# A change to a kernel

A Trainium2 kernel in Tile. Each change is traced through the code before it is run; then its result is given, and at the end why.

## The inputs

From the reference program:

~~~python
kernel_name = 'mk_adaln_d1_jaxref_r4_bb4f68'
~~~

The reference program's inputs, by name, type and shape:

~~~text
L0_attn_x: float32 [8, 2048, 256]
L0_attn_Wq: float32 [256, 1024]
L0_attn_Wk: float32 [256, 1024]
L0_attn_Wv: float32 [256, 1024]
L0_attn_Wo: float32 [1024, 256]
L0_attn_Wa: float32 [256, 16]
L0_attn_ba: float32 [16]
L0_ffn_gate_W: float32 [256, 8]
L0_ffn_gate_b: float32 [8]
L0_ffn_expert_W: float32 [8, 256, 256]
L0_ffn_expert_b: float32 [8, 256]
L0_c: float32 [8, 256]
L0_wmod: float32 [256, 1536]
~~~

## The kernel

This version passes the check below.

~~~python
from contextlib import ExitStack
import concourse.bass as bass
import concourse.tile as tile
from concourse import mybir
from concourse.masks import make_identity
from concourse._compat import with_exitstack
F32 = mybir.dt.float32
AF = mybir.ActivationFunctionType
ALU = mybir.AluOpType
AX = mybir.AxisListType
P = 128
C = 128
G = 2
GT = G * C
DH = 64
LN_EPS = 1e-5
ATTN_EPS = 1e-6
DECAY_SHIFT = 2.0
W_MIN = 0.1
SCORE_MIN = 1e-4
TOP_K = 2
@with_exitstack
def adaln_block_kernel(
    ctx: ExitStack,
    tc: tile.TileContext,
    x: bass.AP,
    wq: bass.AP,
    wk: bass.AP,
    wv: bass.AP,
    wo: bass.AP,
    wa: bass.AP,
    ba: bass.AP,
    gate_w: bass.AP,
    gate_b: bass.AP,
    expert_w: bass.AP,
    expert_b: bass.AP,
    c: bass.AP,
    wmod: bass.AP,
    out: bass.AP,
):
    nc = tc.nc
    B, N, D = x.shape
    F = wq.shape[1]
    H = F // DH
    NP = H // 2
    KD = D // P
    E = gate_w.shape[1]
    NG = N // GT
    cpool = ctx.enter_context(tc.tile_pool(name="cpool", bufs=1))
    psum = ctx.enter_context(tc.tile_pool(name="psum", bufs=2, space=bass.MemoryType.PSUM))
    dram = ctx.enter_context(tc.tile_pool(name="dram", bufs=3, space=bass.MemoryType.DRAM))
    def mm_tile(name):
        return psum.tile([P, 512], F32, tag="mm", name=name, bufs=3)
    def sm_tile(name):
        return psum.tile([P, 4, C], F32, tag="sm", name=name, bufs=2)
    def sc_tile(name):
        return psum.tile([P, 4, C], F32, tag="sc", name=name, bufs=3)
    nc.scalar.preload_act_table_set("natural_log_exp_and_others")
    ident = cpool.tile([P, P], F32, tag="ident", name="ident")
    make_identity(nc, ident)
    ones = cpool.tile([P, P], F32, tag="ones", name="ones")
    nc.gpsimd.memset(ones, 1.0)
    sel = cpool.tile([P, 2, 32], F32, tag="sel", name="sel")
    nc.gpsimd.memset(sel, 0.0)
    for u in range(2):
        for q in range(2):
            nc.gpsimd.memset(sel[q * DH : (q + 1) * DH, u, 2 * q + u : 2 * q + u + 1], 1.0)
    firsts = cpool.tile([P, G, E], F32, tag="firsts", name="firsts")
    for e in range(E):
        nc.vector.memset(firsts[:, :, e : e + 1], float(E - e))
    c_sb = cpool.tile([B, D], F32, tag="c_sb", name="c_sb")
    nc.sync.dma_start(out=c_sb, in_=c)
    wgate_sb = cpool.tile([P, KD, 2, D], F32, tag="wgate_sb", name="wgate_sb")
    wmod_v = wmod.rearrange("(k p) (n s d) -> p k n s d", p=P, n=2, d=D)
    for k in range(KD):
        nc.scalar.dma_start(out=wgate_sb[:, k], in_=wmod_v[:, k, :, 2, :])
    def weights(ap, cols, name, eng):
        t = cpool.tile([P, ap.shape[0] // P, cols], F32, tag=name, name=name)
        eng.dma_start(out=t, in_=ap.rearrange("(k p) f -> p k f", p=P))
        return t
    silu = cpool.tile([B, D], F32, tag="silu", name="silu")
    nc.vector.tensor_scalar(silu, c_sb, -80.0, None, ALU.max)
    nc.scalar.activation(silu, silu, AF.Exp, scale=-1.0)
    nc.vector.tensor_scalar(silu, silu, 1.0, None, ALU.add)
    nc.vector.reciprocal(silu, silu)
    nc.vector.tensor_mul(silu, silu, c_sb)
    pt = mm_tile("pt_silu")
    for k in range(KD):
        nc.tensor.transpose(pt[:, k * B : (k + 1) * B], silu[:, k * P : (k + 1) * P], ident[:B, :B])
    siluT = cpool.tile([P, KD, B], F32, tag="siluT", name="siluT")
    nc.vector.tensor_copy(siluT.rearrange("p k b -> p (k b)"), pt[:, : KD * B])
    modT = {}
    with tc.tile_pool(name="early", bufs=1) as early:
        wmod_sb = early.tile([P, KD, 4, D], F32, tag="wmod_sb", name="wmod_sb")
        for n in range(2):
            for k in range(KD):
                nc.scalar.dma_start(
                    out=wmod_sb[:, k, 2 * n : 2 * n + 2, :], in_=wmod_v[:, k, n, 0:2, :]
                )
        pm = mm_tile("pm_mod")
        for n, which in enumerate((0, 1, 3, 4)):
            t = cpool.tile([P, KD, B], F32, tag=f"modT{which}", name=f"modT{which}")
            modT[which] = t
            for half in range(KD):
                col = (n * KD + half) * B
                for k in range(KD):
                    nc.tensor.matmul(
                        pm[:, col : col + B],
                        wmod_sb[:, k, n, half * P : (half + 1) * P],
                        siluT[:, k, :],
                        start=(k == 0),
                        stop=(k == KD - 1),
                    )
            nc.vector.tensor_scalar(
                t.rearrange("p k b -> p (k b)"),
                pm[:, n * KD * B : (n + 1) * KD * B],
                float(n % 2),
                None,
                ALU.add,
            )
    wk2 = ctx.enter_context(tc.tile_pool(name="wk2", bufs=2))
    def load_x(b, g):
        xt = wk2.tile([P, G, D], F32, tag="xt", name=f"xt_{b}_{g}", bufs=4)
        nc.sync.dma_start(
            out=xt, in_=x[b, g * GT : (g + 1) * GT, :].rearrange("(c p) d -> p c d", p=P)
        )
        return xt
    wa_raw = weights(wa, H, "wa_raw", nc.scalar)
    wa_sb = cpool.tile([P, KD, 32], F32, tag="wa_sb", name="wa_sb")
    nc.gpsimd.memset(wa_sb, 0.0)
    bias_a = cpool.tile([G * 32, 1], F32, tag="bias_a", name="bias_a")
    nc.gpsimd.memset(bias_a, 0.0)
    for k in range(KD):
        nc.vector.tensor_copy(
            wa_sb[:, k, :H].rearrange("p (q j) -> p q j", q=2),
            wa_raw[:, k, :].rearrange("p (j q) -> p q j", q=2),
        )
    for r in range(2 * G):
        row = (r // 2) * 32 + (r % 2) * NP
        nc.sync.dma_start(
            out=bias_a[row : row + NP, :],
            in_=ba.rearrange("(j q o) -> q j o", q=2, o=1)[r % 2],
        )
    wq_sb = weights(wq, F, "wq_sb", nc.sync)
    wk_sb = weights(wk, F, "wk_sb", nc.scalar)
    wv_sb = weights(wv, F, "wv_sb", nc.sync)
    wo_sb = weights(wo, D, "wo_sb", nc.scalar)
    gate_sb = weights(gate_w, E, "gate_sb", nc.scalar)
    gateb_sb = cpool.tile([P, E], F32, tag="gateb_sb", name="gateb_sb")
    nc.sync.dma_start(out=gateb_sb, in_=gate_b.partition_broadcast(P))
    ew_sb = cpool.tile([P, KD, E, D], F32, tag="ew_sb", name="ew_sb")
    for k in range(KD):
        (nc.sync, nc.scalar)[k % 2].dma_start(
            out=ew_sb[:, k], in_=expert_w[:, k * P : (k + 1) * P, :].rearrange("e p f -> p e f")
        )
    eb_sb = cpool.tile([E, D], F32, tag="eb_sb", name="eb_sb")
    nc.sync.dma_start(out=eb_sb, in_=expert_b)
    nc.vector.tensor_scalar(bias_a, bias_a, DECAY_SHIFT, None, ALU.add)
    def gates(b):
        col = wk2.tile([P, KD, P], F32, tag="gcol", name=f"gcol_{b}", bufs=1)
        nc.gpsimd.tensor_copy(col, siluT[:, :, b : b + 1].to_broadcast([P, KD, P]))
        pg = mm_tile(f"pg_{b}")
        for n in range(2):
            for k in range(KD):
                nc.tensor.matmul(
                    pg[:, n * D : (n + 1) * D],
                    col[:, k, :],
                    wgate_sb[:, k, n, :],
                    start=(k == 0),
                    stop=(k == KD - 1),
                )
        sign = wk2.tile([P, 2 * D], F32, tag="low", name=f"gsign_{b}")
        nc.vector.tensor_scalar(sign, pg, 0.0, 2.0, ALU.is_ge, ALU.mult)
        ab = wk2.tile([P, 2 * D], F32, tag="low", name=f"gabs_{b}")
        nc.scalar.activation(ab, pg, AF.Abs)
        nc.vector.tensor_scalar(ab, ab, 0.25, None, ALU.max)
        gt = wk2.tile([P, 2 * D], F32, tag="gt", name=f"gt_{b}", bufs=2)
        nc.vector.scalar_tensor_tensor(gt, sign, 1.0, ab, ALU.subtract, ALU.mult)
        nc.vector.tensor_scalar(gt[:, D:], gt[:, D:], 1.0 / TOP_K, None, ALU.mult)
        return gt.rearrange("p (n d) -> p n d", n=2)
    def norm_stats(sides, tag):
        k = len(sides)
        mv = wk2.tile([P, 2 * G, 2], F32, tag="mv", name=f"mv_{tag}")
        for i, xt in enumerate(sides):
            for ch in range(G):
                st = wk2.tile([P, 6], F32, tag="st", name=f"st_{tag}_{i}_{ch}", bufs=4)
                nc.vector.bn_stats(st, xt[:, ch, :])
                nc.vector.bn_aggr(mv[:, i * G + ch, :], st)
        v = wk2.tile([P, 2 * G], F32, tag="lnv", name=f"lnv_{tag}")
        y = wk2.tile([P, 2 * G], F32, tag="lny", name=f"lny_{tag}")
        n = k * G
        nc.vector.tensor_scalar(v[:, :n], mv[:, :n, 1], LN_EPS, None, ALU.add)
        nc.scalar.activation(y[:, :n], v[:, :n], AF.Ln)
        nc.scalar.activation(y[:, :n], y[:, :n], AF.Exp, scale=-0.5)
        return sides, mv, v, y, n
    def norm_rows(stats, tag):
        sides, mv, v, y, n = stats
        t = wk2.tile([P, 2 * G], F32, tag="lnt", name=f"lnt_{tag}")
        nc.vector.tensor_mul(t[:, :n], v[:, :n], y[:, :n])
        nc.vector.tensor_mul(t[:, :n], t[:, :n], y[:, :n])
        nc.vector.tensor_scalar(t[:, :n], t[:, :n], -0.5, 1.5, ALU.mult, ALU.add)
        nc.vector.tensor_mul(y[:, :n], y[:, :n], t[:, :n])
        rows = []
        for i, xt in enumerate(sides):
            rows.append([])
            for ch in range(G):
                r = wk2.tile([P, D], F32, tag="lnn", name=f"lnn_{tag}_{i}_{ch}", bufs=4)
                at = i * G + ch
                nc.vector.tensor_scalar(
                    r, xt[:, ch, :], mv[:, at, 0:1], y[:, at : at + 1], ALU.subtract, ALU.mult
                )
                rows[-1].append(r)
        return rows
    def modulated(rows, b, shift, scale, tag):
        pn = mm_tile(f"pn_{tag}")
        for ch in range(G):
            for half in range(KD):
                nc.tensor.transpose(
                    pn[:, half * GT + ch * C : half * GT + (ch + 1) * C],
                    rows[ch][:, half * P : (half + 1) * P],
                    ident,
                )
        hT = wk2.tile([P, KD, GT], F32, tag=f"hT{shift}", name=f"hT_{tag}")
        for half in range(KD):
            nc.scalar.activation(
                hT[:, half, :],
                pn[:, half * GT : (half + 1) * GT],
                AF.Identity,
                bias=modT[shift][:, half, b : b + 1],
                scale=modT[scale][:, half, b : b + 1],
            )
        return hT
    def project(hT, nm, tag):
        w = wq_sb if nm == "q" else wk_sb
        r = wk2.tile([P, NP, GT], F32, tag=f"{nm}T", name=f"{nm}T_{tag}")
        yield r
        for jj in range(0, NP, 2):
            pp = mm_tile(f"p{nm}_{tag}_{jj}")
            for j in range(2):
                for k in range(KD):
                    nc.tensor.matmul(
                        pp[:, j * GT : (j + 1) * GT],
                        w[:, k, (jj + j) * P : (jj + j + 1) * P],
                        hT[:, k, :],
                        start=(k == 0),
                        stop=(k == KD - 1),
                    )
            low = wk2.tile([P, 2 * GT], F32, tag="low", name=f"low{nm}_{tag}_{jj}", bufs=2)
            high = r[:, jj : jj + 2, :].rearrange("p j t -> p (j t)")
            nc.scalar.activation(low, pp, AF.Relu, scale=-1.0)
            nc.scalar.activation(low, low, AF.Exp, scale=-1.0)
            nc.vector.scalar_tensor_tensor(high, pp, 0.0, low, ALU.max, ALU.add)
            yield
    R2 = G * 32
    def decays(hT, tag):
        pa = mm_tile(f"pa_{tag}")
        for k in range(KD):
            for ch in range(G):
                nc.tensor.matmul(
                    pa[ch * 32 : (ch + 1) * 32, :C],
                    wa_sb[:, k, :],
                    hT[:, k, ch * C : (ch + 1) * C],
                    start=(k == 0),
                    stop=(k == KD - 1),
                )
        y = wk2.tile([R2, C], F32, tag="ay", name=f"ay_{tag}", bufs=1)
        nc.vector.tensor_scalar(y, pa[:R2, :C], bias_a, 0.0, ALU.add, ALU.min)
        e = wk2.tile([R2, C], F32, tag="ae", name=f"ae_{tag}", bufs=1)
        nc.scalar.activation(e, pa[:R2, :C], AF.Abs, bias=bias_a)
        nc.scalar.activation(e, e, AF.Exp, scale=-1.0)
        nc.scalar.activation(e, e, AF.Ln, bias=1.0)
        nc.vector.tensor_sub(e, e, y)
        le = wk2.tile([R2, 2, C], F32, tag="le", name=f"le_{tag}", bufs=2)
        nc.vector.tensor_tensor_scan(le[:, 0, :], ones[:R2, :C], e, 0.0, ALU.mult, ALU.add)
        nc.scalar.activation(le[:, 1, :], le[:, 0, :], AF.Exp, scale=-1.0)
        led = dram.tile([2, R2, C], F32, tag="led", name=f"led_{tag}")
        nc.sync.dma_start(out=led.rearrange("n r t -> r n t"), in_=le)
        left = wk2.tile([R2, C], F32, tag="left", name=f"left_{tag}", bufs=1)
        nc.vector.tensor_scalar(left, le[:, 0, :], le[:, 0, C - 1 : C], None, ALU.subtract)
        nc.scalar.activation(left, left, AF.Exp)
        a = wk2.tile([R2, C], F32, tag="aa", name=f"aa_{tag}", bufs=1)
        nc.scalar.activation(a, e, AF.Exp, scale=-1.0)
        ad = dram.tile([H, G, C], F32, tag="ad", name=f"ad_{tag}")
        for ch in range(G):
            nc.sync.dma_start(out=ad[:, ch, :], in_=a[ch * 32 : ch * 32 + H, :])
        return le, left, led, ad
    def by_token(le, left, tag):
        pc = mm_tile(f"pc_{tag}")
        nc.tensor.transpose(pc[:, :R2], le[:, 0, :], ident[:R2, :R2])
        nc.tensor.transpose(pc[:, R2 : 2 * R2], left, ident[:R2, :R2])
        lt = wk2.tile([P, 2, G, 32], F32, tag="lt", name=f"lt_{tag}")
        nc.vector.tensor_copy(lt.rearrange("p n c r -> p (n c r)"), pc[:, : 2 * R2])
        return lt
    def spread_pairs(dst, src):
        for q in range(2):
            nc.sync.dma_start(
                out=dst[q * DH : (q + 1) * DH],
                in_=src[q * NP : (q + 1) * NP].partition_broadcast(DH),
            )
    def chunk_decays(led, lt, ch, tag):
        dec = wk2.tile([P, H, C], F32, tag="dec", name=f"dec_{tag}", bufs=2)
        nc.sync.dma_start(out=dec, in_=led[0, ch * 32 : ch * 32 + H, :].partition_broadcast(P))
        el = wk2.tile([P, NP, C], F32, tag="el", name=f"el_{tag}", bufs=2)
        spread_pairs(el, led[1, ch * 32 : ch * 32 + H, :])
        yield dec, el
        nc.gpsimd.affine_select(
            out=dec, in_=dec, compare_op=ALU.is_ge, fill=1e30, base=0,
            pattern=[[0, H], [1, C]], channel_multiplier=-1,
        )
        for h in range(H):
            nc.scalar.activation(
                dec[:, h, :], dec[:, h, :], AF.Exp, scale=-1.0, bias=lt[:, 0, ch, h : h + 1]
            )
            if h % 4 == 3:
                yield
    def key_sums(kT, ad, z, tag):
        at = wk2.tile([P, NP, GT], F32, tag="at", name=f"at_{tag}", bufs=1)
        spread_pairs(at, ad.rearrange("h c t -> h (c t)"))
        zz = wk2.tile([P, NP, GT], F32, tag="zz", name=f"zz_{tag}", bufs=1)
        z_new = wk2.tile([P, NP], F32, tag="z", name=f"z_{tag}")
        yield zz, z_new
        for j in range(NP):
            nc.vector.tensor_tensor_scan(
                zz[:, j, :],
                at[:, j, :],
                kT[:, j, :],
                0.0 if z is None else z[:, j : j + 1],
                ALU.mult,
                ALU.add,
            )
            if j % 2:
                nc.vector.tensor_copy(z_new[:, j - 1 : j + 1], zz[:, j - 1 : j + 1, GT - 1])
                yield
    def denominators(qT, zz, tag):
        pd = mm_tile(f"pd_{tag}")
        for u in range(2):
            for g in range(4):
                nc.tensor.matmul(
                    pd[g * 32 : (g + 1) * 32, :GT],
                    sel[:, u, :],
                    zz[:, 2 * g + u, :],
                    start=(u == 0),
                    stop=(u == 1),
                )
        rd = wk2.tile([P, GT], F32, tag="rd", name=f"rd_{tag}", bufs=1)
        nc.vector.tensor_scalar(rd, pd[:, :GT], ATTN_EPS, None, ALU.add)
        nc.vector.reciprocal(rd, rd)
        rdd = dram.tile([P, GT], F32, tag="rdd", name=f"rdd_{tag}")
        nc.sync.dma_start(out=rdd, in_=rd)
        rbs = []
        for ch in range(G):
            rb = wk2.tile([P, NP, C], F32, tag="rb", name=f"rb_{tag}_{ch}", bufs=2)
            for q in range(2):
                for u in range(2):
                    nc.sync.dma_start(
                        out=rb.rearrange("p (g u) t -> p g u t", u=2)[
                            q * DH : (q + 1) * DH, :, u, :
                        ],
                        in_=rdd.rearrange("(g r) t -> r g t", g=4)[
                            2 * q + u, :, ch * C : (ch + 1) * C
                        ].partition_broadcast(DH),
                    )
            rbs.append(rb)
        return rbs
    class Chunk:
        def __init__(self, cur, ch, S, last, gt, tag):
            self.xt, self.hT, self.qT, self.kT, self.lt = (
                cur.xt, cur.hT, cur.qT, cur.kT, cur.lt
            )
            self.dec, self.el = cur.dec_el[ch]
            self.whole, self.rb = cur.whole[ch], cur.rb[ch]
            self.ch, self.S, self.last, self.gt, self.tag = ch, S, last, gt, tag
            self.tok = slice(ch * C, (ch + 1) * C)
            self.oT = wk2.tile([P, NP, C], F32, tag="oT", name=f"oT_{tag}", bufs=1)
        def scores(self, half):
            sc = [sc_tile(f"sc_{self.tag}_{half}_{q}") for q in range(2)]
            for i in range(4):
                for q in range(2):
                    rows = slice(q * DH, (q + 1) * DH)
                    nc.tensor.matmul(
                        sc[q][:, i, :],
                        self.kT[rows, half * 4 + i, self.tok],
                        self.qT[rows, half * 4 + i, self.tok],
                        start=True,
                        stop=True,
                    )
            for q in range(2):
                w4 = self.dec[:, q * NP + half * 4 : q * NP + half * 4 + 4, :]
                nc.vector.tensor_mul(w4, sc[q], w4)
        def keys(self):
            if self.last:
                return
            self.kd = wk2.tile([P, H, DH], F32, tag="kd", name=f"kd_{self.tag}", bufs=1)
            for i in range(2):
                pk = mm_tile(f"pk_{self.tag}_{i}")
                for j in range(4):
                    nc.tensor.transpose(
                        pk[:, j * P : (j + 1) * P], self.kT[:, i * 4 + j, self.tok], ident
                    )
                nc.vector.tensor_mul(
                    self.kd[:, i * 8 : (i + 1) * 8, :].rearrange("p (j q) d -> p j q d", q=2),
                    pk.rearrange("p (j q d) -> p j q d", q=2, d=DH),
                    self.lt[:, 1, self.ch, :H]
                    .rearrange("p (q j) -> p j q", q=2)[:, i * 4 : i * 4 + 4, :]
                    .unsqueeze(3)
                    .to_broadcast([P, 4, 2, DH]),
                )
        def values(self, i):
            if i == 0:
                self.v = wk2.tile([P, F], F32, tag="v", name=f"v_{self.tag}")
            pv = mm_tile(f"pv_{self.tag}_{i}")
            for k in range(KD):
                nc.tensor.matmul(
                    pv,
                    self.hT[:, k, self.tok],
                    wv_sb[:, k, i * 512 : (i + 1) * 512],
                    start=(k == 0),
                    stop=(k == KD - 1),
                )
            nc.scalar.copy(self.v[:, i * 512 : (i + 1) * 512], pv)
        def outputs(self, half):
            po = sm_tile(f"po_{self.tag}_{half}")
            if self.S is not None:
                for i in range(4):
                    for q in range(2):
                        rows = slice(q * DH, (q + 1) * DH)
                        nc.tensor.matmul(
                            po[rows, i, :],
                            self.S[rows, half * 4 + i, :],
                            self.el[rows, half * 4 + i, :],
                            start=(i == 0),
                            stop=False,
                            skip_group_check=True,
                        )
            for i in range(4):
                for q in range(2):
                    j = half * 4 + i
                    h = 2 * j + q
                    nc.tensor.matmul(
                        po[q * DH : (q + 1) * DH, i, :],
                        self.v[:, h * DH : (h + 1) * DH],
                        self.dec[:, q * NP + j, :],
                        start=(self.S is None and i == 0),
                        stop=True,
                        skip_group_check=True,
                    )
            nc.vector.tensor_mul(
                self.oT[:, half * 4 : half * 4 + 4, :],
                po,
                self.rb[:, half * 4 : half * 4 + 4, :],
            )
        def state(self):
            if self.last:
                return None
            S_new = wk2.tile([P, NP, DH], F32, tag="S", name=f"S_{self.tag}")
            if self.S is not None:
                nc.gpsimd.tensor_mul(
                    S_new, self.S, self.whole.unsqueeze(2).to_broadcast([P, NP, DH])
                )
            ps = sm_tile(f"ps_{self.tag}").rearrange("p i t -> p (i t)").rearrange(
                "p (j d) -> p j d", d=DH
            )
            for j in range(NP):
                for q in range(2):
                    h = 2 * j + q
                    nc.tensor.matmul(
                        ps[q * DH : (q + 1) * DH, j, :],
                        self.kd[:, h, :],
                        self.v[:, h * DH : (h + 1) * DH],
                        start=True,
                        stop=True,
                    )
            if self.S is None:
                nc.vector.tensor_copy(S_new, ps)
            else:
                nc.vector.tensor_add(S_new, ps, S_new)
            return S_new
        def project(self):
            pw = mm_tile(f"pw_{self.tag}")
            for j in range(NP):
                nc.tensor.matmul(
                    pw[:, :D], self.oT[:, j, :], wo_sb[:, j, :], start=(j == 0), stop=(j == NP - 1)
                )
            dx = wk2.tile([P, D], F32, tag="dx", name=f"dx_{self.tag}", bufs=1)
            nc.vector.tensor_mul(dx, pw[:, :D], self.gt[:, 0, :])
            nc.gpsimd.tensor_add(self.xt[:, self.ch, :], self.xt[:, self.ch, :], dx)
    def routing(h2T, tag):
        pg = mm_tile(f"pgate_{tag}")
        for ch in range(G):
            for k in range(KD):
                nc.tensor.matmul(
                    pg[:, ch * E : (ch + 1) * E],
                    h2T[:, k, ch * C : (ch + 1) * C],
                    gate_sb[:, k, :],
                    start=(k == 0),
                    stop=(k == KD - 1),
                )
        def small(nm, cols=E):
            return wk2.tile([P, G, cols], F32, tag=f"r{nm}", name=f"r{nm}_{tag}")
        def wide(ap):
            return ap.to_broadcast([P, G, E])
        p, col, mark, taken, picked = (
            small("p"), small("col", 1), small("mark"), small("taken"), small("picked"),
        )
        nc.vector.tensor_add(
            p,
            pg[:, : G * E].rearrange("p (c e) -> p c e", c=G),
            gateb_sb.unsqueeze(1).to_broadcast([P, G, E]),
        )
        nc.vector.tensor_scalar(p, p, SCORE_MIN, None, ALU.max)
        nc.vector.tensor_reduce(col, p, AX.X, ALU.max)
        nc.vector.tensor_sub(p, p, wide(col))
        nc.scalar.activation(p, p, AF.Exp)
        comb = small("comb")
        yield comb
        nc.vector.tensor_reduce(col, p, AX.X, ALU.add)
        nc.vector.reciprocal(col, col)
        nc.vector.tensor_mul(p, p, wide(col))
        for n in range(TOP_K):
            left = p if n == 0 else mark
            if n:
                nc.vector.scalar_tensor_tensor(mark, picked, -2.0, p, ALU.mult, ALU.add)
            nc.vector.tensor_reduce(col, left, AX.X, ALU.max)
            nc.vector.tensor_tensor(mark, left, wide(col), ALU.is_equal)
            nc.vector.tensor_mul(mark, mark, firsts)
            nc.vector.tensor_reduce(col, mark, AX.X, ALU.max)
            one = picked if n == 0 else taken
            nc.vector.tensor_tensor(one, mark, wide(col), ALU.is_equal)
            if n:
                nc.vector.tensor_add(picked, picked, taken)
            yield
        nc.vector.scalar_tensor_tensor(comb, p, W_MIN, picked, ALU.max, ALU.mult)
        nc.vector.tensor_reduce(col, comb, AX.X, ALU.add)
        nc.vector.reciprocal(col, col)
        nc.vector.tensor_mul(comb, comb, wide(col))
        yield
    def experts(xt, h2T, comb, gt, b, g, tag):
        acc = wk2.tile([P, G, D], F32, tag="acc", name=f"acc_{tag}")
        pt = mm_tile(f"pct_{tag}")
        for ch in range(G):
            nc.tensor.transpose(pt[:E, ch * C : (ch + 1) * C], comb[:, ch, :], ident)
        combT = wk2.tile([E, GT], F32, tag="combT", name=f"combT_{tag}")
        nc.vector.tensor_copy(combT, pt[:E, :GT])
        yield
        pb = mm_tile(f"pb_{tag}")
        for ch in range(G):
            nc.tensor.matmul(
                pb[:, ch * D : (ch + 1) * D],
                combT[:, ch * C : (ch + 1) * C],
                eb_sb,
                start=True,
                stop=True,
            )
        nc.scalar.copy(acc.rearrange("p c d -> p (c d)"), pb)
        yield
        for ch in range(G):
            for ee in range(0, E, 2):
                pz = mm_tile(f"pz_{tag}_{ch}_{ee}")
                for k in range(KD):
                    nc.tensor.matmul(
                        pz,
                        h2T[:, k, ch * C : (ch + 1) * C],
                        ew_sb[:, k, ee : ee + 2, :].rearrange("p e f -> p (e f)"),
                        start=(k == 0),
                        stop=(k == KD - 1),
                    )
                for e in range(2):
                    nc.vector.scalar_tensor_tensor(
                        acc[:, ch, :],
                        pz[:, e * D : (e + 1) * D],
                        comb[:, ch, ee + e : ee + e + 1],
                        acc[:, ch, :],
                        ALU.mult,
                        ALU.add,
                    )
                if ee + 2 == E:
                    nc.gpsimd.tensor_mul(acc[:, ch, :], acc[:, ch, :], gt[:, 1, :])
                    nc.gpsimd.tensor_add(xt[:, ch, :], xt[:, ch, :], acc[:, ch, :])
                if ee + 2 == E and ch == G - 1:
                    nc.sync.dma_start(
                        out=out[b, g * GT : (g + 1) * GT, :].rearrange("(c p) d -> p c d", p=P),
                        in_=xt,
                    )
                yield
    class Group:
        def __init__(self, n):
            self.b, self.g = divmod(n, NG)
            self.tag = f"{self.b}_{self.g}"
            self.xt = load_x(self.b, self.g)
            self.dec_el, self.whole, self.rb = [None] * G, [None] * G, [None] * G
            self.last = self.g == NG - 1
    def advance(gen, k=1):
        for _ in range(k):
            if gen is not None:
                next(gen, None)
    def decayed_queries(x, ch):
        if x.g == 0 and ch == 0:
            return
        el = x.dec_el[ch][1]
        x.whole[ch] = wk2.tile([P, NP], F32, tag="whole", name=f"whole_{x.tag}_{ch}", bufs=3)
        nc.gpsimd.tensor_copy(x.whole[ch], el[:, :, C - 1])
        nc.gpsimd.tensor_mul(el, el, x.qT[:, :, ch * C : (ch + 1) * C])
    total = B * NG
    live = {0: Group(0)}
    live[0].gt = gates(0)
    rows = norm_rows(norm_stats([live[0].xt], "first"), "first")
    S = z = None
    with tc.manual_schedule():
        for n in range(-1, total + 1):
            here, ahead, prev = live.get(n), live.get(n + 1), live.pop(n - 1, None)
            if n + 2 < total:
                live[n + 2] = Group(n + 2)
            kp = qp = dk = zk = ex = rt = None
            c0 = c1 = None
            if here:
                if here.g == 0:
                    S = None
                c0 = Chunk(here, 0, S, False, here.gt, f"{here.tag}_0")
                c0.scores(0)
                c0.keys()
            if ahead:
                ahead.hT = modulated(rows[0], ahead.b, 0, 1, f"a{ahead.tag}")
            if here:
                c0.scores(1)
            if prev:
                prev.h2T = modulated(rows[-1], prev.b, 3, 4, f"f{prev.tag}")
            if here:
                c0.values(0)
                c0.values(1)
            if ahead:
                le, left, led, ad = decays(ahead.hT, ahead.tag)
            if prev:
                rt = routing(prev.h2T, prev.tag)
                comb = next(rt)
            if ahead:
                kp = project(ahead.hT, "k", ahead.tag)
                ahead.kT = next(kp)
                zk = key_sums(ahead.kT, ad, None if ahead.g == 0 else z, ahead.tag)
                zz, z = next(zk)
            advance(kp)
            if here:
                c0.outputs(0)
            advance(rt)
            if here:
                c0.outputs(1)
                S = c0.state()
            advance(rt)
            advance(kp)
            if ahead:
                ahead.lt = by_token(le, left, ahead.tag)
                dk = chunk_decays(led, ahead.lt, 0, f"{ahead.tag}_0")
                ahead.dec_el[0] = next(dk)
            advance(rt)
            if here:
                c0.project()
            advance(kp, 2)
            if prev:
                ex = experts(prev.xt, prev.h2T, comb, prev.gt, prev.b, prev.g, prev.tag)
            if here:
                c1 = Chunk(here, 1, S, here.last, here.gt, f"{here.tag}_1")
                c1.scores(0)
                c1.keys()
            advance(ex)
            advance(dk)
            if here:
                c1.scores(1)
            advance(ex)
            if here:
                c1.values(0)
            advance(zk)
            if here:
                c1.values(1)
            advance(dk)
            advance(zk)
            if ahead:
                qp = project(ahead.hT, "q", ahead.tag)
                ahead.qT = next(qp)
            for jj in range(4):
                advance(qp)
                advance(dk, jj % 2)
                if jj >= 2:
                    advance(zk)
                if ahead:
                    nc.gpsimd.tensor_mul(
                        zz[:, 2 * jj : 2 * jj + 2, :],
                        zz[:, 2 * jj : 2 * jj + 2, :],
                        ahead.qT[:, 2 * jj : 2 * jj + 2, :],
                    )
                if here and jj == 1:
                    c1.outputs(0)
                    c1.outputs(1)
                    S = c1.state()
            if ahead:
                decayed_queries(ahead, 0)
                dk = chunk_decays(led, ahead.lt, 1, f"{ahead.tag}_1")
                ahead.dec_el[1] = next(dk)
            if here:
                c1.project()
            advance(ex, 2)
            if n + 2 < total and n + 2 > 0:
                far = live[n + 2]
                far.gt = gates(far.b) if far.g == 0 else live[n + 1].gt
            after = [live[n + 2].xt] if n + 2 < total else []
            if here:
                after.append(here.xt)
            if after:
                stats = norm_stats(after, f"s{n}")
            advance(ex, 2)
            if ahead:
                ahead.rb = denominators(ahead.qT, zz, ahead.tag)
                advance(dk)
            for part in range(4):
                if after and part == 2:
                    rows = norm_rows(stats, f"{n}")
                advance(ex)
                advance(dk)
            if ahead:
                decayed_queries(ahead, 1)
_INS = [
    "L0_attn_x", "L0_attn_Wq", "L0_attn_Wk", "L0_attn_Wv", "L0_attn_Wo", "L0_attn_Wa",
    "L0_attn_ba", "L0_ffn_gate_W", "L0_ffn_gate_b", "L0_ffn_expert_W", "L0_ffn_expert_b",
    "L0_c", "L0_wmod",
]
_OUTS = [((8, 2048, 256), "float32")]
def kernel(**inputs):
    import numpy as _np
    import concourse.bacc as _bacc
    import concourse.tile as _tile
    from concourse import mybir as _mybir
    from concourse.bass_utils import run_bass_kernel_spmd as _run
    nc = _bacc.Bacc("TRN2", target_bir_lowering=False, num_devices=1)
    arrays, args = {}, []
    for name in _INS:
        a = _np.ascontiguousarray(inputs[name])
        arrays[f"in_{name}_dram"] = a
        args.append(
            nc.dram_tensor(
                f"in_{name}_dram", a.shape, _mybir.dt.from_np(a.dtype), kind="ExternalInput"
            ).ap()
        )
    for i, (shape, dtype) in enumerate(_OUTS):
        dt = _mybir.dt.from_np(_np.dtype(dtype))
        args.append(nc.dram_tensor(f"out_{i}_dram", shape, dt, kind="ExternalOutput").ap())
    with _tile.TileContext(nc) as tc:
        adaln_block_kernel(tc, *args)
    r = _run(nc, [arrays], core_ids=[0])
    return r.results[0]["out_0_dram"]
~~~

## The check

Each version is built for the chip and then run in the instruction-level simulator with its race detector on. The run must end, and the outputs must be finite and agree with the reference within bounds. A version can fail by a data race, a semaphore race, a deadlock, NaN or inf, wrong values, a read of memory that it has not written, or a refusal by the build. The simulator fills memory that was never written with NaN and refuses most reads of bytes that still belong to an earlier tile. Tile gives a tile its slot at its first write; tiles of one tag take their slots in the order in which the code first writes them, while other ready work may be reordered; a deadlock over slots is found when the kernel is built.

## Change 1, to the kernel above

~~~diff
--- before.py
+++ after.py
@@ -215,11 +215,14 @@
         pn = mm_tile(f"pn_{tag}")
         for ch in range(G):
             for half in range(KD):
-                nc.tensor.transpose(
-                    pn[:, half * GT + ch * C : half * GT + (ch + 1) * C],
-                    rows[ch][:, half * P : (half + 1) * P],
-                    ident,
-                )
+                for u in range(2):
+                    part = slice(u * DH, (u + 1) * DH)
+                    to = half * GT + ch * C + u * DH
+                    nc.tensor.transpose(
+                        pn[:, to : to + DH],
+                        rows[ch][part, half * P : (half + 1) * P],
+                        ident[part, part],
+                    )
         hT = wk2.tile([P, KD, GT], F32, tag=f"hT{shift}", name=f"hT_{tag}")
         for half in range(KD):
             nc.scalar.activation(
@@ -394,9 +397,13 @@
             for i in range(2):
                 pk = mm_tile(f"pk_{self.tag}_{i}")
                 for j in range(4):
-                    nc.tensor.transpose(
-                        pk[:, j * P : (j + 1) * P], self.kT[:, i * 4 + j, self.tok], ident
-                    )
+                    for q in range(2):
+                        part = slice(q * DH, (q + 1) * DH)
+                        nc.tensor.transpose(
+                            pk[:, (2 * j + q) * DH : (2 * j + q + 1) * DH],
+                            self.kT[part, i * 4 + j, self.tok],
+                            ident[part, part],
+                        )
                 nc.vector.tensor_mul(
                     self.kd[:, i * 8 : (i + 1) * 8, :].rearrange("p (j q) d -> p j q d", q=2),
                     pk.rearrange("p (j q d) -> p j q d", q=2, d=DH),
~~~

### Trace

1. The diff, hunk by hunk.
- Hunk 1, `modulated`: each 128×128 `nc.tensor.transpose` into `pn` (pool `psum`, tag "mm", bufs=3, [128, 512] fp32) becomes two. Each reads `rows[ch][part, ...]` and `ident[part, part]` on partitions 0–63 (u=0) or 64–127 (u=1) and writes 64 columns of `pn`.
- Hunk 2, `Chunk.keys`: each transpose into `pk` (tag "mm") becomes two, reading `self.kT[part, ...]` and `ident[part, part]` for q=0,1 and writing 64 columns of `pk`.
- No pool, tag, bufs count, tile name or reader changes. Both hunks double a run of TensorE instructions.

2. Constants. The output is (8, 2048, 256), so B=8, D=256, KD=2, GT=256, NG=8. `values(0)` and `values(1)` cover 2×512 columns, so F=1024, H=16, NP=8. An "mm" tile holds 512×4 = 2048 bytes per partition, which is one PSUM bank. All of `pn` lies in one bank, and so does all of `pk`.

3. Hunk 1 indices. `to = half * GT + ch * C + u * DH`.
- ch=0, half=0: u=0 writes columns 0:64, u=1 writes 64:128.
- ch=0, half=1: 256:320 and 320:384.
- ch=1, half=0: 128:192 and 192:256.
- ch=1, half=1: 384:448 and 448:512.

Is every column written once, with the same value as before? The input is [64 tokens, 128 features], so the output is [128 features, 64 tokens] on partitions 0–127. Token u·64+t of chunk ch lands at column half·256+ch·128+u·64+t, the column the single transpose gave it. The eight writes tile 0:512. The reader `pn[:, half * GT : (half + 1) * GT]` therefore finds no unwritten column.

4. Hunk 2 indices. `pk[:, (2 * j + q) * DH : (2 * j + q + 1) * DH]`.
- j=0: columns 0:64 and 64:128.
- j=2: 256:320 and 320:384.
- j=3: 384:448 and 448:512.

The input `self.kT[part, i * 4 + j, self.tok]` is [64 features, 128 tokens], and the output is [128 tokens, 64]. The reader views the tile as `pk.rearrange("p (j q d) -> p j q d", q=2, d=DH)`, so column (2j+q)·64+d holds feature q·64+d of pair i·4+j. That is the old layout, and with i=1 the index reaches pair 7 < NP. In terms of values both hunks are exact.

5. Operand legality.
- `ident[part, part]` is a diagonal block of the identity, so it is a 64×64 identity. `make_identity(nc, ident)` writes the tile before the main loop.
- Both SBUF operands start on the same partition, 0 or 64. The Trainium skill, "TensorE: Matmul & The Clock Gate", states that a transpose is a matmul with the identity as one operand, and that the row tile position follows the start partition of the two operands, at 0/32/64/96. Starts of 0 and 64 meet that rule.
- The output starts at partition 0, is fp32, and spans 64 columns inside one bank.
- No refusal by the build follows from the printed lines.

6. Accumulation bits. Could the u=1 transpose spoil the u=0 columns through the written-bits? Each transpose is a single write with nothing accumulated on top of it. A first-in-group write clears bits over the bank, not data, and no later matmul adds onto `pn` or `pk`. In program order the data survives, so the bits give no wrong value.

7. Neighbours on TensorE in hunk 1. The u=0 transpose is row tile 0 (array rows 0–63). The next TensorE instruction is u=1, row tile 64 (rows 64–127). Both write `pn` on partitions 0–127, which means the same bank and all four quadrants, in disjoint columns.

Does anything keep the two writes apart in time?
- There is no data dependency: the inputs are different partitions of `rows[ch]`, and the outputs are different columns.
- No other engine's instruction lies between them in the loop, and no semaphore wait is written.
- Tile gives two TensorE instructions queue order only, which suffices within one row tile and not across row tiles.
- Matmuls on distinct row groups run concurrently, starting a few nanoseconds apart, so start order in the queue does not separate their writes.

The Trainium skill, "PSUM — Partial Sum Buffer", states that different row tiles cannot access one bank at the same time and that software must synchronise them. It also records that two TensorE writes from different row tiles of one tiling mode into one bank × quadrant raise the collision error at four or more fp32 columns. These writes are 64 columns wide. The pair is an unordered bank conflict.

8. Does the unchanged code show that such pairs are tolerated? Each place with operands on partition 64 is checked.
- `scores`: `sc = [sc_tile(...) for q in range(2)]` gives each row tile its own tile, and so its own bank.
- `outputs`, first loop: row tile q writes `po[rows, i, :]`. The bank is shared, but q=0 uses quadrants 0–1 and q=1 uses quadrants 2–3.
- `state`, `decays` and `denominators`: operands span partitions 0–127 and only the output partitions differ.
- `by_token`: both transposes use `ident[:R2, :R2]`, row tile 0.

None of these places has two row tiles of one tiling mode on one bank × quadrant, so the pattern of step 7 is new with this change.

9. First occurrence. At n=−1, `here` is None and `ahead` is `live[0]`, so `ahead.hT = modulated(rows[0], ahead.b, 0, 1, ...)` runs. The first pair is ch=0, half=0: columns 0:64 from row tile 0 and 64:128 from row tile 64. Both wait on the same row tile `lnn_first_0_0`, so they become ready together. Every later call repeats the alternation eight times, through the last call at n=64 for `prev`.

10. Hunk 2 has the same shape. At n=0, `c0.keys()` writes `pk[:, 0:64]` from row tile 0 and `pk[:, 64:128]` from row tile 64, both on partitions 0–127 of one bank, back to back. This is a second conflict, met one trip later. It is skipped only where `self.last` returns early.

11. Remaining places.
- Slots: the number and first-write order of "mm" tiles are unchanged, so no new cycle over the three slots arises.
- Readers: the ScalarE activation on `pn` and the VectorE `tensor_mul` on `pk` depend on all eight writes through Tile's tracking.
- Space: no tile is added.

12. Weighing. Indices, shapes, coverage and operands hold in both hunks, which removes wrong layout, unwritten reads and deadlock as causes. What remains is the pair of TensorE writes from row tiles 0 and 64 into one bank on the same quadrants, ordered by nothing but the queue. The pair is present on every schedule, first in `pn` at n=−1 and then in `pk` at n=0. How the builder treats a transpose with operands at partition 64 is not printed, so a refusal cannot be shown. The forecast is a PSUM bank conflict reported as a data race in the first `modulated` call.

Verdict before the run: it fails with a data race (chance of passing: 14 in 100).

### Result

The version failed with a data race.

~~~text
PsumBankConflict: PSUM bank conflict (core 0): PE WRITE(pn_a0_0_211) and the earlier PE WRITE(pn_a0_0_211) both use PSUM bank 0, partitions 0-31, and nothing orders them: the earlier instruction is PE instruction #23 and engine PE is only synchronized with PE instructions through #22. PSUM collision: two Tensor Engine matmuls from different row tiles (stationary operands at SBUF partitions 0 and 64, tiling mode 64x128) write the same PSUM bank quadrant (partitions 0-127 and 0-127) without ordering. The PE array runs different row tiles of one tiling mode concurrently; on trn2 this is NRT error 1004 (PSUM_COLLISION) at 4 or more fp32 columns per matmul and silently wrong sums at 1-2 columns.
Prior Instruction I-212 :  PE Matmult wait:S[DVE_49]>=34 out=[dt.float32@pn_a0_0_211_set:[[512, 128], [1, 64]]] in=[dt.float32@ident_64_set:[[128, 64], [1, 64]], dt.float32@lnn_first_0_0_203_set:[[256, 64], [1, 128]]] start_tensor_calc=True stop_tensor_calc=True is_transpose=True tile_size=(64, 128) tile_position=(0, 0) 
Current Instruction I-213 :  PE Matmult out=[dt.float32@pn_a0_0_211_set+64:[[512, 128], [1, 64]]] in=[dt.float32@ident_64_set+8256:[[128, 64], [1, 64]], dt.float32@lnn_first_0_0_203_set+16384:[[256, 64], [1, 128]]] start_tensor_calc=True stop_tensor_calc=True is_transpose=True tile_size=(64, 128) tile_position=(64, 0) 
~~~

## Trying a fix

Step 7 found it: I-212 (tile_position (0, 0)) and I-213 (tile_position (64, 0)) write columns 0:64 and 64:128 of pn_a0_0_211, bank 0, unordered. Step 10 names the same slip in `pk`. Each row tile needs its own PSUM tile in both places.

~~~diff
--- before.py
+++ after.py
@@ -213,12 +213,12 @@
         return rows
     def modulated(rows, b, shift, scale, tag):
-        pn = mm_tile(f"pn_{tag}")
+        pn = [mm_tile(f"pn_{tag}_{u}") for u in range(2)]
         for ch in range(G):
             for half in range(KD):
                 for u in range(2):
                     part = slice(u * DH, (u + 1) * DH)
-                    to = half * GT + ch * C + u * DH
+                    to = (half * G + ch) * DH
                     nc.tensor.transpose(
-                        pn[:, to : to + DH],
+                        pn[u][:, to : to + DH],
                         rows[ch][part, half * P : (half + 1) * P],
                         ident[part, part],
@@ -226,11 +226,14 @@
         hT = wk2.tile([P, KD, GT], F32, tag=f"hT{shift}", name=f"hT_{tag}")
         for half in range(KD):
-            nc.scalar.activation(
-                hT[:, half, :],
-                pn[:, half * GT : (half + 1) * GT],
-                AF.Identity,
-                bias=modT[shift][:, half, b : b + 1],
-                scale=modT[scale][:, half, b : b + 1],
-            )
+            for u in range(2):
+                nc.scalar.activation(
+                    hT[:, half, :].rearrange("p (c u d) -> p c u d", u=2, d=DH)[:, :, u, :],
+                    pn[u][:, half * G * DH : (half + 1) * G * DH].rearrange(
+                        "p (c d) -> p c d", d=DH
+                    ),
+                    AF.Identity,
+                    bias=modT[shift][:, half, b : b + 1],
+                    scale=modT[scale][:, half, b : b + 1],
+                )
         return hT
     def project(hT, nm, tag):
@@ -395,21 +398,20 @@
                 return
             self.kd = wk2.tile([P, H, DH], F32, tag="kd", name=f"kd_{self.tag}", bufs=1)
-            for i in range(2):
-                pk = mm_tile(f"pk_{self.tag}_{i}")
-                for j in range(4):
-                    for q in range(2):
-                        part = slice(q * DH, (q + 1) * DH)
-                        nc.tensor.transpose(
-                            pk[:, (2 * j + q) * DH : (2 * j + q + 1) * DH],
-                            self.kT[part, i * 4 + j, self.tok],
-                            ident[part, part],
-                        )
+            pk = [mm_tile(f"pk_{self.tag}_{q}") for q in range(2)]
+            for j in range(NP):
+                for q in range(2):
+                    part = slice(q * DH, (q + 1) * DH)
+                    nc.tensor.transpose(
+                        pk[q][:, j * DH : (j + 1) * DH],
+                        self.kT[part, j, self.tok],
+                        ident[part, part],
+                    )
+            for q in range(2):
                 nc.vector.tensor_mul(
-                    self.kd[:, i * 8 : (i + 1) * 8, :].rearrange("p (j q) d -> p j q d", q=2),
-                    pk.rearrange("p (j q d) -> p j q d", q=2, d=DH),
-                    self.lt[:, 1, self.ch, :H]
-                    .rearrange("p (q j) -> p j q", q=2)[:, i * 4 : i * 4 + 4, :]
-                    .unsqueeze(3)
-                    .to_broadcast([P, 4, 2, DH]),
+                    self.kd.rearrange("p (j q) d -> p j q d", q=2)[:, :, q, :],
+                    pk[q].rearrange("p (j d) -> p j d", d=DH),
+                    self.lt[:, 1, self.ch, q * NP : (q + 1) * NP]
+                    .unsqueeze(2)
+                    .to_broadcast([P, NP, DH]),
                 )
         def values(self, i):
~~~

Every bank now takes writes from one row tile only. Tag "mm" keeps three slots; `modulated` holds two at once, and earlier "mm" tiles have their readers already written, so no slot cycle arises. PSUM stays at eight banks. Each `pn` tile fills 256 columns, all read; each `pk` tile fills 512. The remaining risk is the strided views of `hT` and `kd`, whose indices match the old layout. Chance of passing: 90 in 100.

The patched version passed the check.

The run confirms that giving each row tile its own tile for `pn` and `pk` removes the conflict; the patched version was not run on a chip. It cures the fault and keeps both splits. It gives up the single activation per `half`: `modulated` now issues four, not two. "Every bank now takes writes from one row tile only" is too wide: `po` still takes writes from both, in the first loop of `outputs` in different quadrants.

## Why change 1 failed

The rule comes from the message and agrees with the Trainium skill, "PSUM — Partial Sum Buffer": different row tiles of one tiling mode may not write one bank × quadrant without synchronisation. A chip would be harmed, since 64 columns is above the four at which error 1004 is raised. Before the change, each of these transposes read all 128 partitions, so both places had a single row tile.

The trace in hindsight. Step 7 decided it, and step 9 named the exact pair. One count in step 9 is false: each call of `modulated` issues eight transposes, so the u=0, u=1 alternation occurs four times per call, not eight.

The doubt in step 12 about the builder is settled: a transpose with operands at partition 64 was built, with `tile_size=(64, 128)`. Step 5 rested on the unprinted body of `make_identity`, and step 2 inferred F=1024 from `values`. The `pk` conflict of step 10 was never reported by a run: the failing run stopped at `pn`, and the patched version separates the row tiles in both places.

To carry over. When a transpose or matmul is split by the start partition of its operands, check whether pieces on different row tiles write the same PSUM bank and the same output quadrants with nothing but queue order between them. Disjoint columns do not separate them; a PSUM tile per row tile does.
